# Second attention of a two-layer decoder: per-head weight and bias staging on GpSimd inside a five-engine streamed softmax pipeline

A Trainium2 kernel in raw Bass, reviewed for correctness before it was run.

## The reference

~~~python
import numpy as np
import jax
import jax.numpy as jnp
def _softmax(x, axis=-1):
    return jax.nn.softmax(x, axis=axis)
def _gelu(x):
    return jax.nn.gelu(x, approximate=True)
def _silu(x):
    return jax.nn.silu(x)
def _sigmoid(x):
    return jax.nn.sigmoid(x)
def _layernorm(x, axis=-1, eps=1e-05):
    m = jnp.mean(x, axis=axis, keepdims=True)
    v = jnp.var(x, axis=axis, keepdims=True)
    return (x - m) / jnp.sqrt(v + eps)
def _scatter_add(tgt, idx, src, axis=0):
    return tgt.at[idx].add(src)
def _segment_sum(src, seg, n):
    return jax.ops.segment_sum(src, seg, n)
kernel_name = 'mk_seq_preln_d2_jaxref_r8_9b059a'
def setup_inputs(seed: int=0):
    np.random.seed(seed)
    _w = jnp.asarray
    def _L0_attn_setup():
        import jax, jax.numpy as jnp
        import numpy as np
        B, S, D = (2, 256, 256)
        H = 16
        HD = D // H
        key = jax.random.key(seed)
        k1, k2, k3, k4, k5 = jax.random.split(key, 5)
        x = jax.random.normal(k1, (B, S, D), dtype=jnp.bfloat16)
        W_qkv = (jax.random.normal(k2, (D, 3 * D), dtype=jnp.float32) * (1.0 / np.sqrt(D))).astype(jnp.bfloat16)
        b_qkv = (jax.random.normal(k3, (3 * D,), dtype=jnp.float32) * 0.02).astype(jnp.bfloat16)
        W_out = (jax.random.normal(k4, (D, D), dtype=jnp.float32) * (1.0 / np.sqrt(D))).astype(jnp.bfloat16)
        b_out = (jax.random.normal(k5, (D,), dtype=jnp.float32) * 0.02).astype(jnp.bfloat16)
        return {'x': x, 'W_qkv': W_qkv, 'b_qkv': b_qkv, 'W_out': W_out, 'b_out': b_out}
    _L0_attn_in = _L0_attn_setup()
    def _L0_ffn_setup():
        import jax, jax.numpy as jnp
        import numpy as np
        TOP_K = 2
        key = jax.random.key(seed)
        k1, k2, k3, k4, k5 = jax.random.split(key, 5)
        B, S, H, O, E = (2, 128, 256, 256, 8)
        hidden_states = jax.random.normal(k1, (B, S, H), dtype=jnp.float32)
        router_w = jax.random.normal(k2, (O * E, H), dtype=jnp.float32) * 0.02
        router_b = jnp.zeros((O * E,), dtype=jnp.float32)
        expert_w = jax.random.normal(k3, (E, O, H), dtype=jnp.float32) * 0.02
        expert_b = jnp.zeros((E, O), dtype=jnp.float32)
        return {'hidden_states': hidden_states, 'router_w': router_w, 'router_b': router_b, 'expert_w': expert_w, 'expert_b': expert_b}
    _L0_ffn_in = _L0_ffn_setup()
    def _L1_attn_setup():
        import jax, jax.numpy as jnp
        import numpy as np
        import math
        B, S, H, Dh, Dr, HID, C = (2, 256, 16, 128, 64, 256, 64)
        def _linear(x, w, b):
            return x @ w.T + b
        def _rope(x):
            d = x.shape[-1]
            s = x.shape[2]
            inv_freq = 1.0 / 10000.0 ** (jnp.arange(0, d, 2, dtype=jnp.float32) / d)
            sinusoid = jnp.arange(s, dtype=jnp.float32)[:, None] * inv_freq[None, :]
            sin, cos = (jnp.sin(sinusoid), jnp.cos(sinusoid))
            x1 = x[..., 0::2]
            x2 = x[..., 1::2]
            rot = jnp.stack([x1 * cos - x2 * sin, x1 * sin + x2 * cos], axis=-1)
            return rot.reshape(x.shape)
        key = jax.random.key(seed)
        ks = jax.random.split(key, 9)
        sc = 0.02
        return {'x': jax.random.normal(ks[0], (B, S, HID), jnp.float32), 'd_kv_w': jax.random.normal(ks[1], (C, HID), jnp.float32) * sc, 'd_kv_b': jnp.zeros((C,), jnp.float32), 'u_k_w': jax.random.normal(ks[2], (H * Dh, C), jnp.float32) * sc, 'u_k_b': jnp.zeros((H * Dh,), jnp.float32), 'u_v_w': jax.random.normal(ks[3], (H * Dh, C), jnp.float32) * sc, 'u_v_b': jnp.zeros((H * Dh,), jnp.float32), 'd_q_w': jax.random.normal(ks[4], (C, HID), jnp.float32) * sc, 'd_q_b': jnp.zeros((C,), jnp.float32), 'u_q_w': jax.random.normal(ks[5], (H * Dh, C), jnp.float32) * sc, 'u_q_b': jnp.zeros((H * Dh,), jnp.float32), 'qr_w': jax.random.normal(ks[6], (H * Dr, C), jnp.float32) * sc, 'qr_b': jnp.zeros((H * Dr,), jnp.float32), 'out_w': jax.random.normal(ks[7], (HID, H * Dh), jnp.float32) * sc, 'out_b': jnp.zeros((HID,), jnp.float32)}
    _L1_attn_in = _L1_attn_setup()
    def _L1_ffn_setup():
        import jax, jax.numpy as jnp
        import numpy as np
        HIDDEN = 256
        INTER = 1024
        SCALE = 64.0
        def fwht(x):
            orig_shape = x.shape
            n = orig_shape[-1]
            x = x.reshape(-1, n)
            h = 1
            while h < n:
                x = x.reshape(-1, n // (2 * h), 2, h)
                a, b = (x[:, :, 0, :], x[:, :, 1, :])
                x = jnp.stack([a + b, a - b], axis=2).reshape(-1, n)
                h *= 2
            return (x / jnp.sqrt(jnp.asarray(n, x.dtype))).reshape(orig_shape)
        key = jax.random.key(seed)
        ks = jax.random.split(key, 8)
        inp = jax.random.normal(ks[0], (4, 256, HIDDEN), dtype=jnp.float32)
        SU_ug = jnp.where(jax.random.bernoulli(ks[1], 0.5, (HIDDEN,)), 1.0, -1.0).astype(jnp.float32)
        SU_dp = jnp.where(jax.random.bernoulli(ks[2], 0.5, (INTER,)), 1.0, -1.0).astype(jnp.float32)
        Wscale_ug = jax.random.uniform(ks[3], (2 * INTER,), jnp.float32, 0.5, 1.5)
        Wscale_dp = jax.random.uniform(ks[4], (HIDDEN,), jnp.float32, 0.5, 1.5)
        W_up = jax.random.normal(ks[5], (INTER, HIDDEN), dtype=jnp.float32) * 0.02
        W_gate = jax.random.normal(ks[6], (INTER, HIDDEN), dtype=jnp.float32) * 0.02
        W_down = jax.random.normal(ks[7], (HIDDEN, INTER), dtype=jnp.float32) * 0.02
        return {'input': inp, 'SU_ug': SU_ug, 'SU_dp': SU_dp, 'Wscale_ug': Wscale_ug, 'Wscale_dp': Wscale_dp, 'W_up': W_up, 'W_gate': W_gate, 'W_down': W_down}
    _L1_ffn_in = _L1_ffn_setup()
    _d = {'L0_attn_x': _L0_attn_in['x'], 'L0_attn_W_qkv': _L0_attn_in['W_qkv'], 'L0_attn_b_qkv': _L0_attn_in['b_qkv'], 'L0_attn_W_out': _L0_attn_in['W_out'], 'L0_attn_b_out': _L0_attn_in['b_out'], 'L0_ffn_router_w': _L0_ffn_in['router_w'], 'L0_ffn_router_b': _L0_ffn_in['router_b'], 'L0_ffn_expert_w': _L0_ffn_in['expert_w'], 'L0_ffn_expert_b': _L0_ffn_in['expert_b'], 'L1_attn_d_kv_w': _L1_attn_in['d_kv_w'], 'L1_attn_d_kv_b': _L1_attn_in['d_kv_b'], 'L1_attn_u_k_w': _L1_attn_in['u_k_w'], 'L1_attn_u_k_b': _L1_attn_in['u_k_b'], 'L1_attn_u_v_w': _L1_attn_in['u_v_w'], 'L1_attn_u_v_b': _L1_attn_in['u_v_b'], 'L1_attn_d_q_w': _L1_attn_in['d_q_w'], 'L1_attn_d_q_b': _L1_attn_in['d_q_b'], 'L1_attn_u_q_w': _L1_attn_in['u_q_w'], 'L1_attn_u_q_b': _L1_attn_in['u_q_b'], 'L1_attn_qr_w': _L1_attn_in['qr_w'], 'L1_attn_qr_b': _L1_attn_in['qr_b'], 'L1_attn_out_w': _L1_attn_in['out_w'], 'L1_attn_out_b': _L1_attn_in['out_b'], 'L1_ffn_SU_ug': _L1_ffn_in['SU_ug'], 'L1_ffn_SU_dp': _L1_ffn_in['SU_dp'], 'L1_ffn_Wscale_ug': _L1_ffn_in['Wscale_ug'], 'L1_ffn_Wscale_dp': _L1_ffn_in['Wscale_dp'], 'L1_ffn_W_up': _L1_ffn_in['W_up'], 'L1_ffn_W_gate': _L1_ffn_in['W_gate'], 'L1_ffn_W_down': _L1_ffn_in['W_down']}
    _x0 = _d['L0_attn_x']
    _d['L0_attn_x'] = jax.random.normal(jax.random.fold_in(jax.random.key(seed), 1), (1, 2048, 256), dtype=_x0.dtype)
    del _x0
    return _d
def reference(L0_attn_x, L0_attn_W_qkv, L0_attn_b_qkv, L0_attn_W_out, L0_attn_b_out, L0_ffn_router_w, L0_ffn_router_b, L0_ffn_expert_w, L0_ffn_expert_b, L1_attn_d_kv_w, L1_attn_d_kv_b, L1_attn_u_k_w, L1_attn_u_k_b, L1_attn_u_v_w, L1_attn_u_v_b, L1_attn_d_q_w, L1_attn_d_q_b, L1_attn_u_q_w, L1_attn_u_q_b, L1_attn_qr_w, L1_attn_qr_b, L1_attn_out_w, L1_attn_out_b, L1_ffn_SU_ug, L1_ffn_SU_dp, L1_ffn_Wscale_ug, L1_ffn_Wscale_dp, L1_ffn_W_up, L1_ffn_W_gate, L1_ffn_W_down):
    def _L0_attn_ref(x, W_qkv, b_qkv, W_out, b_out):
        import jax, jax.numpy as jnp
        import numpy as np
        B, S, D = (2, 256, 256)
        H = 16
        HD = D // H
        n_batch, n_tokens, _ = x.shape
        qkv = x @ W_qkv + b_qkv
        q, k, v = jnp.split(qkv, 3, axis=-1)
        q_h = q.reshape(n_batch, n_tokens, H, HD).transpose(0, 2, 1, 3)
        k_h = k.reshape(n_batch, n_tokens, H, HD).transpose(0, 2, 1, 3)
        v_h = v.reshape(n_batch, n_tokens, H, HD).transpose(0, 2, 1, 3)
        scale = jnp.asarray(np.sqrt(HD), dtype=x.dtype)
        coef = jnp.einsum('bhqd,bhkd->bhqk', q_h, k_h) / scale
        causal = jnp.tril(jnp.ones((n_tokens, n_tokens), dtype=bool))
        coef = jnp.where(causal[None, None], coef, jnp.asarray(-jnp.inf, dtype=coef.dtype))
        attn = jax.nn.softmax(coef, axis=-1)
        att_h = jnp.einsum('bhqk,bhkd->bhqd', attn, v_h)
        att = att_h.transpose(0, 2, 1, 3).reshape(n_batch, n_tokens, D)
        return att @ W_out + b_out
    def _L0_ffn_ref(hidden_states, router_w, router_b, expert_w, expert_b):
        import jax, jax.numpy as jnp
        import numpy as np
        TOP_K = 2
        B, S, H = hidden_states.shape
        E, O, _ = expert_w.shape
        T = B * S
        h = hidden_states.reshape(T, H)
        logits = (h @ router_w.T + router_b).reshape(T, O, E)
        probs = jax.nn.softmax(logits.astype(jnp.float32), axis=-1)
        w, sel = jax.lax.top_k(probs, TOP_K)
        w = w / jnp.sum(w, axis=-1, keepdims=True)
        w = w.astype(h.dtype)
        t_idx = jnp.arange(T)[:, None, None]
        c = jnp.zeros((T, E), dtype=h.dtype).at[t_idx, sel].add(w)
        expert_out = jnp.einsum('th,eoh->teo', h, expert_w) + expert_b[None, :, :]
        final = jnp.einsum('te,teo->to', c, expert_out)
        return final.reshape(B, S, O)
    def _L1_attn_ref(x, d_kv_w, d_kv_b, u_k_w, u_k_b, u_v_w, u_v_b, d_q_w, d_q_b, u_q_w, u_q_b, qr_w, qr_b, out_w, out_b):
        import jax, jax.numpy as jnp
        import numpy as np
        import math
        B, S, H, Dh, Dr, HID, C = (2, 256, 16, 128, 64, 256, 64)
        def _linear(x, w, b):
            return x @ w.T + b
        def _rope(x):
            d = x.shape[-1]
            s = x.shape[2]
            inv_freq = 1.0 / 10000.0 ** (jnp.arange(0, d, 2, dtype=jnp.float32) / d)
            sinusoid = jnp.arange(s, dtype=jnp.float32)[:, None] * inv_freq[None, :]
            sin, cos = (jnp.sin(sinusoid), jnp.cos(sinusoid))
            x1 = x[..., 0::2]
            x2 = x[..., 1::2]
            rot = jnp.stack([x1 * cos - x2 * sin, x1 * sin + x2 * cos], axis=-1)
            return rot.reshape(x.shape)
        b, s, _ = x.shape
        kv_c = _linear(x, d_kv_w, d_kv_b)
        k_c = _linear(kv_c, u_k_w, u_k_b).reshape(b, s, H, Dh)
        k_r = _linear(kv_c, qr_w, qr_b).reshape(b, s, H, Dr)
        v = _linear(kv_c, u_v_w, u_v_b).reshape(b, s, H, Dh)
        q_c_lat = _linear(x, d_q_w, d_q_b)
        q_c = _linear(q_c_lat, u_q_w, u_q_b).reshape(b, s, H, Dh)
        q_r = _linear(q_c_lat, qr_w, qr_b).reshape(b, s, H, Dr)
        q_r = _rope(q_r.transpose(0, 2, 1, 3)).transpose(0, 2, 1, 3)
        k_r = _rope(k_r.transpose(0, 2, 1, 3)).transpose(0, 2, 1, 3)
        q = jnp.concatenate([q_c, q_r], axis=-1)
        k = jnp.concatenate([k_c, k_r], axis=-1)
        scale = 1.0 / math.sqrt(Dh + Dr)
        scores = jnp.einsum('bqhd,bkhd->bhqk', q, k) * scale
        probs = jax.nn.softmax(scores, axis=-1)
        ctx = jnp.einsum('bhqk,bkhd->bqhd', probs, v).reshape(b, s, H * Dh)
        return _linear(ctx, out_w, out_b)
    def _L1_ffn_ref(input, SU_ug, SU_dp, Wscale_ug, Wscale_dp, W_up, W_gate, W_down):
        import jax, jax.numpy as jnp
        import numpy as np
        HIDDEN = 256
        INTER = 1024
        SCALE = 64.0
        def fwht(x):
            orig_shape = x.shape
            n = orig_shape[-1]
            x = x.reshape(-1, n)
            h = 1
            while h < n:
                x = x.reshape(-1, n // (2 * h), 2, h)
                a, b = (x[:, :, 0, :], x[:, :, 1, :])
                x = jnp.stack([a + b, a - b], axis=2).reshape(-1, n)
                h *= 2
            return (x / jnp.sqrt(jnp.asarray(n, x.dtype))).reshape(orig_shape)
        n = SU_ug.shape[0]
        x = input.reshape(-1, n)
        x = fwht(x * SU_ug) / SCALE
        x_up = x @ W_up.T * (Wscale_ug[:INTER] * SCALE)
        x_gate = x @ W_gate.T * (Wscale_ug[INTER:] * SCALE)
        x = jax.nn.silu(x_gate) * x_up
        x = fwht(x * SU_dp) / SCALE
        x = x @ W_down.T * (Wscale_dp * SCALE)
        return x.reshape(input.shape)
    x = L0_attn_x
    x = x + _L0_attn_ref(_layernorm(x, axis=-1), L0_attn_W_qkv, L0_attn_b_qkv, L0_attn_W_out, L0_attn_b_out)
    x = x + _L0_ffn_ref(_layernorm(x, axis=-1), L0_ffn_router_w, L0_ffn_router_b, L0_ffn_expert_w, L0_ffn_expert_b)
    x = x + _L1_attn_ref(_layernorm(x, axis=-1), L1_attn_d_kv_w, L1_attn_d_kv_b, L1_attn_u_k_w, L1_attn_u_k_b, L1_attn_u_v_w, L1_attn_u_v_b, L1_attn_d_q_w, L1_attn_d_q_b, L1_attn_u_q_w, L1_attn_u_q_b, L1_attn_qr_w, L1_attn_qr_b, L1_attn_out_w, L1_attn_out_b)
    x = x + _L1_ffn_ref(_layernorm(x, axis=-1), L1_ffn_SU_ug, L1_ffn_SU_dp, L1_ffn_Wscale_ug, L1_ffn_Wscale_dp, L1_ffn_W_up, L1_ffn_W_gate, L1_ffn_W_down)
    return x
_drawn_inputs = setup_inputs
def setup_inputs(seed=0):
    import zlib
    import numpy as np
    out = dict(_drawn_inputs(seed))
    spreads = {'L0_ffn_router_b': (0.0, 0.1),
     'L0_ffn_expert_b': (0.0, 0.1),
     'L1_attn_d_kv_b': (0.0, 0.1),
     'L1_attn_u_k_b': (0.0, 0.1),
     'L1_attn_u_v_b': (0.0, 0.1),
     'L1_attn_d_q_b': (0.0, 0.1),
     'L1_attn_u_q_b': (0.0, 0.1),
     'L1_attn_qr_b': (0.0, 0.1),
     'L1_attn_out_b': (0.0, 0.1)}
    factors = {}
    for name, (base, spread) in spreads.items():
        noise = np.random.default_rng([zlib.crc32(name.encode()), seed]).standard_normal(out[name].shape)
        drawn = base * np.exp(spread * noise) if base else spread * noise
        out[name] = jnp.asarray(drawn.astype(out[name].dtype))
    for name, factor in factors.items():
        out[name] = (out[name] * factor).astype(out[name].dtype)
    return out
~~~

## The kernel before

This version read memory that it had not written, or went out of bounds:

~~~text
RuntimeError: Attempt to read data for sbuf tensor beta (id: 77) accessed memory that's potentially conflicting with
  - ew1 (line 44, 
~~~

Parts that the change does not touch are left out, as marked.

~~~python
from contextlib import ExitStack
import concourse.bass as bass
import numpy as np
from concourse import mybir
F32 = mybir.dt.float32
BF16 = mybir.dt.bfloat16
F16 = mybir.dt.float16
F32R = mybir.dt.float32r
ACT = mybir.ActivationFunctionType
ALU = mybir.AluOpType
AX_X = mybir.AxisListType.X
P = 128
BANK = 512
EPS = 1e-5
MASKED = -1e30
class Chain:
    def __init__(self, sem):
        self.sem, self.n = sem, 0
    def next(self):
        self.n += 1
        return self.n
def walked(order):
# ... lines 23 to 28 left out
def decoder_two_layers(nc, x_in, wq0, bq0, wk0, bk0, wv, bv, wout, bout, rwT, ewT, eb3, c_pick,
# ... lines 30 to 32 left out
    T, D = x_in.shape[1], x_in.shape[2]
    NT, KD, NB = T // P, D // P, T // BANK
    NH, HD = 16, 16
    E, O = 8, D
    EO = E * O
    C, DH = 64, 128
    INTER = wupT.shape[1]
    NI = INTER // P
    pe, dve, act, pool, sp = nc.tensor, nc.vector, nc.scalar, nc.gpsimd, nc.sync
    top = ExitStack()
    def sb(ctx, name, shape, dt=F32):
        return ctx.enter_context(nc.sbuf_tensor(name, shape, dt))
    def sem(name):
        return top.enter_context(nc.semaphore(name))
    def eight_banks(ctx, use):
        single = [ctx.enter_context(nc.psum_tensor(f"{n}{use}", [P, w * BANK], F32))
# ... lines 49 to 121 left out
    def first_attention():
        L = ExitStack()
# ... lines 124 to 127 left out
        PAIRS, W = NH // 2, HD + 1
# ... lines 129 to 146 left out
        N = ExitStack()
# ... lines 148 to 150 left out
        M = ExitStack()
        PT = sb(M, "PT0", [P, 2, 4 * 3 * BANK + 10 * P], BF16)
# ... lines 153 to 171 left out
        LOADS, MOE_LOADS = 12 * 16, 4 * 16
# ... lines 173 to 518 left out
    def mixture():
        L = ExitStack()
# ... lines 521 to 697 left out
    def second_attention():
        nonlocal psS, psT, psO, psP, psTb, eight
        L = ExitStack()
        SCALE = float(DH + C) ** -0.5
        LIFT = 14.0
        KV_TOP = 1024.0
        latent, rotary = slice(C, 2 * C), slice(0, C)
        lat_hi = sb(L, "lat_hi", [P, T], F32R)
        lat_lo = sb(L, "lat_lo", [P, T], F32R)
        kv16 = sb(L, "kv16", [P, NT, 2 * C], F16)
        BT = sb(L, "BT", [P, NH, D])
        fold_hi = sb(L, "fold_hi", [C, NH, C], F32R)
        fold_lo = sb(L, "fold_lo", [C, NH, C], F32R)
        beta = sb(L, "beta", [P, NH])
        qr_hi = [sb(L, f"qr_hi{r}", [P, NH, C], F32R) for r in range(2)]
        qr_lo = [sb(L, f"qr_lo{r}", [P, NH, C], F32R) for r in range(2)]
        br = [sb(L, f"br{r}", [P, NH]) for r in range(2)]
        trig = sb(L, "trig", [P, 2, T])
        def fold_weights():
            N = ExitStack()
# ... lines 718 to 740 left out
            FIRST, MORE = 6 * 16, 13 * 16
            def sync():
# ... lines 743 to 747 left out
                for r, src in enumerate((qr1T, qr2T)):
                    for rows in (rotary, latent):
                        sp.dma_start(qr_s[r][rows, :, :], src).then_inc(loaded_more, 16)
                for r, src in enumerate((br1, br2)):
                    for rows in (rotary, latent):
                        sp.dma_start(br[r][rows, :], src).then_inc(loaded_more, 16)
                for rows in (rotary, latent):
                    sp.dma_start(trig[rows, :, :], c_trig.rearrange("r p n -> p r n")).then_inc(loaded_more, 16)
                sp.dma_start(outw_s[:, :, :], outwT.rearrange("(h p) n -> p h n", p=P)).then_inc(loaded_first, 16)
# ... lines 757 to 796 left out
            def vector():
# ... lines 798 to 803 left out
                dve.wait_ge(dve_step.sem, dve_step.next())
                dve.tensor_reduce(top_kv[latent, 0:1], latf[latent, :], AX_X, ALU.max, apply_absolute_value=True).then_inc(dve_step.sem, 1)
                dve.tensor_copy(lat_hi[:, :], latf[:, :]).then_inc(dve_step.sem, 1)
                dve_step.next()
                dve.wait_ge(dve_step.sem, dve_step.next())
                dve.tensor_scalar(kv_unit[latent, 0:1], top_kv[latent, 0:1], 1e-30, 1.0 / KV_TOP, ALU.max, ALU.mult).then_inc(dve_step.sem, 1)
                dve.wait_ge(dve_step.sem, dve_step.next())
                dve.tensor_copy(kv_unit[rotary, 0:1], kv_unit[latent, 0:1])
                dve.reciprocal(kv_unit[latent, 1:2], kv_unit[latent, 0:1]).then_inc(dve_step.sem, 1)
                dve.wait_ge(dve_step.sem, dve_step.next())
                dve.tensor_scalar(lats[latent, :], latf[latent, :], kv_unit[latent, 1:2], None, ALU.mult).then_inc(lat_split, 1)
                dve.tensor_tensor(lat_lo[:, :], latf[:, :], lat_hi[:, :].bitcast(F32), ALU.subtract).then_inc(lat_split, 1)
                for g in range(NT // 4):
# ... lines 817 to 856 left out
                dve.wait_ge(beta_ready, 1)
                dve.tensor_scalar(beta[latent, :], psP[0:C, 0:NH], -SCALE, None, ALU.mult).then_inc(dve_step.sem, 1)
                dve.wait_ge(dve_step.sem, dve_step.next())
            def scalar():
# ... lines 861 to 873 left out
        QS, RING = 6, 4
        HB = 2 * BANK
        BY_POOL = 256
        eight.close()
        banks = ExitStack()
        psS = banks.enter_context(nc.psum_tensor("psS6", [P, 3, HB], F32))
        psO = banks.enter_context(nc.psum_tensor("psOb", [P, BANK], F32))
        psP = banks.enter_context(nc.psum_tensor("psPb", [P, BANK], F32))
# ... lines 882 to 893 left out
        partsT = sb(L, "partsT", [P, RING, 2, HB // P, P], F16)
        beta_h = sb(L, "beta_h", [P, 1])
        cT = sb(L, "cT", [P, P])
        part = sb(L, "part", [P, D])
        lows = sb(L, "lows", [P, 2, 2])
        shift = sb(L, "shift", [P, 2])
        filled, weights_in = sem("b_filled"), sem("b_weights")
        piece_ready, rotated, folded, joined = sem("b_piece"), sem("b_rotated"), sem("b_folded"), sem("b_joined")
        score_ready, half_min, shift_ready, exp_done = sem("b_score"), sem("b_half_min"), sem("b_shift"), sem("b_exp")
# ... lines 903 to 906 left out
        TILES = NH * NT
# ... lines 908 to 927 left out
        def tensor():
            def project(head, piece):
# ... lines 930 to 935 left out
                if rotated_by(head, piece):
                    pe.wait_ge(rotated, rotated_by(head, piece))
                pe.wait_ge(weights_in, 11 * (head + 1))
                if kind < 2:
                    pe.matmul(psP[:, :], wr_lo[kind][:, :], lat_hi[:, cols], start=True, stop=False)
                    pe.matmul(psP[:, :], wr_hi[kind][:, :], lat_lo[:, cols], start=False, stop=False)
                    pe.matmul(psP[:, :], wr_hi[kind][:, :], lat_hi[:, cols], start=False, stop=True).then_inc(piece_ready, 1)
                else:
                    fl2, fh2 = (w[:, :, :].rearrange("p a n -> p (a n)") for w in (fl, fh))
                    pe.matmul(psP[:, :], fl2, lat_hi[0:C, cols], start=True, stop=False)
                    pe.matmul(psP[:, :], fh2, lat_lo[0:C, cols], start=False, stop=False)
                    pe.matmul(psP[:, :], fh2, lat_hi[0:C, cols], start=False, stop=True).then_inc(piece_ready, 1)
            def scores(n, g):
                if n >= TILES:
                    return
                head, i = divmod(n, NT)
                slot, b = q_slot(head, i // 4), head % 2
                q = slice((i % 4) * P, (i % 4 + 1) * P)
                if 2 * n + g >= 3:
                    pe.wait_ge(exp_done, 2 * n + g - 2)
                if i == 0 and g == 0:
                    pe.wait_ge(joined, 28 * (head + 1))
                for m in range(2):
                    bank = psS[:, (2 * n + g) % 3, m * BANK:(m + 1) * BANK]
                    k = slice((2 * g + m) * BANK, (2 * g + m + 1) * BANK)
                    pe.matmul(bank, q_lo[:, slot, q], k_hi[b][:, k], start=True, stop=False)
                    pe.matmul(bank, q_hi[:, slot, q], k_lo[b][:, k], start=False, stop=False)
                    ins = pe.matmul(bank, q_hi[:, slot, q], k_hi[b][:, k], start=False, stop=True)
                ins.then_inc(score_ready, 1)
            def context(n, g):
                if not 0 <= n < TILES:
                    return
                s = half_at(n, g)
                pe.wait_ge(landed[s], 16 * turns(n, g))
                if g == 0 and n:
                    pe.wait_ge(ctx_taken, n)
                for m in range(HB // P):
                    for half in range(2):
                        ins = pe.matmul(psO[:, 0:P], kv16[:, g * (HB // P) + m, :], partsT[:, s, half, m, :],
                                        start=(g == 0 and m == 0 and half == 0),
                                        stop=(g == 1 and m == HB // P - 1 and half == 1))
                ins.then_inc(pv_done, 1)
            def output(n, at):
                if n < 0:
                    return
                pe.wait_ge(ctx_taken, n + 1)
                rot_free, fold_free = bank_free(at)
                pe.wait_ge(rotated, rot_free)
                pe.wait_ge(folded, fold_free)
                if n:
                    pe.wait_ge(out_taken, n)
                pe.matmul(psP[:, 0:D], cT[:, :], BT[:, n // NT, :], start=True, stop=True).then_inc(out_ready, 1)
            pe.wait_ge(filled, 1)
            for piece in range(12):
                project(0, piece)
            scores(0, 0)
            scores(0, 1)
            for n in range(TILES + 2):
                scores(n + 1, 0)
                if n < TILES and piece_at(n) is not None:
                    project(n // NT + 1, piece_at(n))
                context(n - 2, 1)
                scores(n + 1, 1)
                output(n - 2, min(n, TILES - 1))
                context(n - 1, 0)
        def vector():
            for b in range(2):
                dve.tensor_copy(k_hi[b][latent, :], lat_hi[latent, :].bitcast(F32))
                dve.tensor_copy(k_lo[b][latent, :], lat_lo[latent, :].bitcast(F32)).then_inc(dve_step.sem, 1)
                dve.wait_ge(dve_step.sem, dve_step.next())
            for w in (*wr_hi, *wr_lo):
                ins = dve.tensor_scalar(w[:, :], ident[:, :], 0.0, None, ALU.mult)
            ins.then_inc(filled, 1)
            def rotate(head, piece):
                j, kind = divmod(piece, 3)
                cols = slice(j * BANK, (j + 1) * BANK)
                dve.wait_ge(piece_ready, 12 * head + piece + 1)
                if head or j:
                    dve.wait_ge(joined, 28 * head + 7 * (j - 1) + 6)
                dve.scalar_tensor_tensor(out=rot[kind][:, :], in0=psP[:, :], scalar=br[kind][:, head:head + 1],
                                         in1=trig[:, kind, cols], op0=ALU.add, op1=ALU.mult).then_inc(rotated, 1)
            def half(n, g):
                if n >= TILES:
                    return
                dve.wait_ge(score_ready, 2 * n + g + 1)
                if g == 0 and n >= 2:
                    dve.wait_ge(shift_ready, n - 1)
                dve.tensor_reduce(lows[:, n % 2, g:g + 1], psS[:, (2 * n + g) % 3, :], AX_X, ALU.min).then_inc(half_min, 1)
            def whole_min(n):
                if n >= TILES:
                    return
                dve.wait_ge(half_min, 2 * n + 2)
                if n >= 2:
                    dve.wait_ge(exp_done, 2 * n - 2)
                dve.tensor_scalar(shift[:, n % 2:n % 2 + 1], lows[:, n % 2, 0:1], lows[:, n % 2, 1:2],
                                  LIFT * float(np.log(2.0)), ALU.min, ALU.add).then_inc(shift_ready, 1)
            def low(n, g):
                if n >= TILES:
                    return
                s = half_at(n, g)
                dve.wait_ge(high_done, 2 * n + g + 1)
                dve.tensor_tensor(parts[:, s, 1, BY_POOL:HB], prob[:, g, BY_POOL:HB], parts[:, s, 0, BY_POOL:HB],
                                  ALU.subtract).then_inc(low_by_vector, 1)
            def take_context(n):
                if not 0 <= n < TILES:
                    return
                dve.wait_ge(pv_done, 2 * n + 2)
                if n:
                    dve.wait_ge(out_ready, n)
                dve.tensor_copy(cT[:, :], psO[:, 0:P]).then_inc(ctx_taken, 1)
            def invert(n):
                if n >= TILES:
                    return
                p = n % 2
                dve.wait_ge(exp_done, 2 * n + 2)
                if n >= 2:
                    dve.wait_ge(out_taken, n - 1)
                dve.reduce_sum(den[:, p, 2:3], den[:, p, 0:2], AX_X).then_inc(dve_step.sem, 1)
                dve.wait_ge(dve_step.sem, dve_step.next())
                dve.reciprocal(rden[:, p:p + 1], den[:, p, 2:3]).then_inc(inverted, 1)
            for piece in range(12):
                if piece % 3 < 2:
                    rotate(0, piece)
            half(0, 0)
            half(0, 1)
            whole_min(0)
            for n in range(TILES + 2):
                half(n + 1, 0)
                low(n, 0)
                if n < TILES and piece_at(n) is not None and piece_at(n) % 3 < 2:
                    rotate(n // NT + 1, piece_at(n))
                take_context(n - 2)
                half(n + 1, 1)
                whole_min(n + 1)
                low(n, 1)
                invert(n - 1) if n else None
            dve.wait_ge(out_added, TILES)
        def scalar():
            def fold(head, piece, halves_scored):
                j = piece // 3
                slot = q_slot(head, j)
                act.wait_ge(piece_ready, 12 * head + piece + 1)
                if head or j:
                    act.wait_ge(joined, 28 * head + 7 * j)
                act.wait_ge(weights_in, 11 * (head + 1))
                act.activation(whole[latent, :], psP[latent, :], ACT.Identity, bias=beta_h[latent, 0:1], scale=-SCALE)
                if halves_scored:
                    act.wait_ge(score_ready, halves_scored)
                act.activation(q_hi[latent, slot, :], psP[latent, :], ACT.Identity, bias=beta_h[latent, 0:1],
                               scale=-SCALE).then_inc(folded, 1)
            def exponential(n, g):
                if n >= TILES:
                    return
                p = n % 2
                if g == 0:
                    act.wait_ge(shift_ready, n + 1)
                    if n >= 2:
                        act.wait_ge(inverted, n - 1)
                if n:
                    act.wait_ge(low_by_vector, 2 * (n - 1) + g + 1)
                    act.wait_ge(low_by_pool, 2 * (n - 1) + g + 1)
                act.activation(prob[:, g, :], psS[:, (2 * n + g) % 3, :], ACT.Exp, bias=shift[:, p:p + 1], scale=-1.0,
                               accum_out=den[:, p, g:g + 1]).then_inc(exp_done, 1)
            def high(n, g):
                if n >= TILES:
                    return
                s = half_at(n, g)
                act.wait_ge(exp_done, 2 * n + g + 1)
                if turns(n, g) > 1:
                    act.wait_ge(landed[s], 16 * (turns(n, g) - 1))
                act.copy(parts[:, s, 0, :], prob[:, g, :]).then_inc(high_done, 1)
            def normalise(n):
                if n < 0:
                    return
                act.wait_ge(out_ready, n + 1)
                act.wait_ge(inverted, n + 1)
                if n:
                    act.wait_ge(out_added, n)
                act.activation(part[:, :], psP[:, 0:D], ACT.Copy, scale=rden[:, n % 2:n % 2 + 1]).then_inc(out_taken, 1)
            for piece in range(2, 12, 3):
                fold(0, piece, 0)
            for n in range(TILES + 2):
                exponential(n, 0)
                high(n, 0)
                if n < TILES and piece_at(n) is not None and piece_at(n) % 3 == 2:
                    fold(n // NT + 1, piece_at(n), 2 * (n + 1))
                exponential(n, 1)
                high(n, 1)
                normalise(n - 2)
        def gpsimd():
            def take_weights(head):
                if head:
                    pool.wait_ge(piece_ready, 12 * head)
                    pool.wait_ge(folded, 4 * head)
                done = 11 * head
                for r in range(2):
                    for w, src in ((wr_hi[r], qr_hi[r]), (wr_lo[r], qr_lo[r])):
                        for rows in (rotary, latent):
                            pool.tensor_copy(w[rows, rows], src[rows, head, :]).then_inc(weights_in, 1)
                            done += 1
                            pool.wait_ge(weights_in, done)
                for w, src in ((fh, fold_hi), (fl, fold_lo)):
                    pool.tensor_copy(w[:, :, :], src[:, head:head + 1, :].broadcast_to([C, 2, C])).then_inc(weights_in, 1)
                    done += 1
                    pool.wait_ge(weights_in, done)
                pool.tensor_copy(beta_h[:, :], beta[:, head:head + 1]).then_inc(weights_in, 1)
                pool.wait_ge(weights_in, done + 1)
            def join(head, piece, halves_scored):
                j, kind = divmod(piece, 3)
                cols, b, slot = slice(j * BANK, (j + 1) * BANK), head % 2, q_slot(head, j)
                done = 28 * head + 7 * j
                if kind == 1:
                    pool.wait_ge(rotated, 8 * head + 2 * j + 2)
                    if halves_scored:
                        pool.wait_ge(score_ready, halves_scored)
                    for rows, hi, lo in ((rotary, q_hi[rotary, slot, :], q_lo[rotary, slot, :]),
                                         (latent, k_hi[b][rotary, cols], k_lo[b][rotary, cols])):
                        for dst in (hi, whole[rotary, :]):
                            pool.tensor_tensor(dst, rot[0][rows, :], rot[1][rows, :], ALU.add).then_inc(joined, 1)
                            done += 1
                            pool.wait_ge(joined, done)
                        pool.tensor_tensor(lo, whole[rotary, :], hi.bitcast(F32), ALU.subtract).then_inc(joined, 1)
                        done += 1
                        pool.wait_ge(joined, done)
                elif kind == 2:
                    pool.wait_ge(folded, 4 * head + j + 1)
                    if halves_scored:
                        pool.wait_ge(score_ready, halves_scored)
                    pool.tensor_tensor(q_lo[latent, slot, :], whole[latent, :], q_hi[latent, slot, :].bitcast(F32),
                                       ALU.subtract).then_inc(joined, 1)
                    pool.wait_ge(joined, done + 7)
            def low(n, g):
                if n >= TILES:
                    return
                s = half_at(n, g)
                pool.wait_ge(high_done, 2 * n + g + 1)
                pool.tensor_tensor(parts[:, s, 1, 0:BY_POOL], prob[:, g, 0:BY_POOL], parts[:, s, 0, 0:BY_POOL],
                                   ALU.subtract).then_inc(low_by_pool, 1)
            def add(n):
                if n < 0:
                    return
                pool.wait_ge(out_taken, n + 1)
                pool.tensor_tensor(x2[:, n % NT, :], x2[:, n % NT, :], part[:, :], ALU.add).then_inc(out_added, 1)
                pool.wait_ge(out_added, n + 1)
            pool.wait_ge(filled, 1)
            take_weights(0)
            for piece in range(12):
                join(0, piece, 0)
            for n in range(TILES + 2):
                low(n, 0)
                add(n - 3)
                low(n, 1)
                if n < TILES and piece_at(n) is not None:
                    join(n // NT + 1, piece_at(n), 2 * (n + 1))
                if n < TILES and n % NT == 0 and n // NT + 1 < NH:
                    take_weights(n // NT + 1)
            add(TILES - 1)
        def sync():
            for n in range(TILES):
                for g in range(2):
                    s = half_at(n, g)
                    sp.wait_ge(low_by_vector, 2 * n + g + 1)
                    sp.wait_ge(low_by_pool, 2 * n + g + 1)
                    if turns(n, g) > 1:
                        sp.wait_ge(pv_done, 2 * n + g + 1 - RING)
                    sp.dma_start_transpose(partsT[:, s, :, :, :].rearrange("p a m q -> p (a m) q"),
                                           parts[:, s, :, :].rearrange("p a k -> p (a k)")).then_inc(landed[s], 16)
        vector()
        scalar()
        tensor()
        gpsimd()
        sync()
        nc.all_engine_barrier()
        banks.close()
        eight = ExitStack()
        psS, psT, psO, psP, psTb = eight_banks(eight, 1)
        L.close()
    def gated():
        L = ExitStack()
        hD = sb(L, "hD", [P, NT, D])
        hDT = [sb(L, f"hDT{q}", [P, KD, T], F32R) for q in range(2)]
        had = sb(L, "had", [P, 2, P])
        wug = sb(L, "wug", [P, 2, KD, INTER])
        wdn = sb(L, "wdn", [P, NI, D])
        wugH = [sb(L, f"wugH{q}", [P, 2, KD, INTER], F32R) for q in range(2)]
        wdnH = sb(L, "wdnH", [P, NI, D])
        su1 = sb(L, "su1", [P, KD])
        su2 = sb(L, "su2", [P, NI])
        wsc = sb(L, "wsc", [P, 2, NI])
        wsd = sb(L, "wsd", [P, D])
        y = sb(L, "y", [P, NI, BANK])
        sg = sb(L, "sg", [P, 2, BANK])
        ot = sb(L, "ot", [P, 2, D])
        loaded, stored = sem("f_loaded"), [sem(f"f_stored{b}") for b in range(2)]
        var_ready, root_ready, rows_ready = sem("f_var"), sem("f_root"), sem("f_rows")
        scales_ready = sem("f_scales")
        up_ready, up_high, up_low = sem("f_up_ready"), sem("f_up_high"), sem("f_up_low")
        butterflied, turned, h_high, h_low = sem("f_butterfly"), sem("f_turned"), sem("f_h_high"), sem("f_h_low")
        down_ready, down_taken = sem("f_down_ready"), sem("f_down_taken")
        gate_ready, silu_done, inner_done = sem("f_gate"), sem("f_silu"), sem("f_inner")
        out_ready, out_added = sem("f_out"), sem("f_out_added")
        LOADS = 8 * 16
        def minus(a, b):
            return bin(a & b).count("1") % 2
        halvings = [1 << s for s in range(NI.bit_length() - 1)]
        last, other = (wdn, wdnH) if len(halvings) % 2 == 0 else (wdnH, wdn)
        def sync():
            sp.dma_start(had[:, :, :], c_had.rearrange("s p n -> p s n")).then_inc(loaded, 16)
            for u, w in enumerate((wupT, wgateT)):
                sp.dma_start(wug[:, u, :, :], w.rearrange("(k p) n -> p k n", p=P)).then_inc(loaded, 16)
            sp.dma_start(wdn[:, :, :], wdownT.rearrange("(k p) n -> p k n", p=P)).then_inc(loaded, 16)
            sp.dma_start(su1[:, :], su_ug).then_inc(loaded, 16)
            sp.dma_start(su2[:, :], su_dp).then_inc(loaded, 16)
            sp.dma_start(wsc[:, :, :], ws_ug).then_inc(loaded, 16)
            sp.dma_start(wsd[:, :], ws_dp.partition_broadcast(P)).then_inc(loaded, 16)
            for t in range(NT):
                sp.wait_ge(out_added, t + 1)
                sp.dma_start(out[0, t * P:(t + 1) * P, :], ot[:, t % 2, :]).then_inc(stored[t % 2], 16)
            sp.wait_ge(stored[0], 16 * (NT // 2))
            sp.wait_ge(stored[1], 16 * (NT // 2))
        def tensor():
            pe.wait_ge(loaded, LOADS)
            n = 0
            for u in range(2):
                for k in range(KD):
                    for c in range(INTER // BANK):
                        bank = psS[:, (n % 4) * BANK:(n % 4 + 1) * BANK]
                        if n >= 4:
                            pe.wait_ge(up_low, n - 3)
                        for g in range(KD):
                            ins = pe.matmul(bank, had[:, minus(k, g), :], wug[:, u, g, c * BANK:(c + 1) * BANK],
                                            start=(g == 0), stop=(g == KD - 1))
                        ins.then_inc(up_ready, 1)
                        n += 1
            for g in range(KD * NT // 4):
                k, t0 = g // (NT // 4), 4 * (g % (NT // 4))
                if g >= 2:
                    pe.wait_ge(h_low, g - 1)
                for m in range(4):
                    pe.wait_ge(rows_ready, t0 + m + 1)
                    ins = pe.transpose(psT[g % 2][:, m * P:(m + 1) * P], hD[:, t0 + m, k * P:(k + 1) * P], ident[:, :])
                ins.then_inc(turned, 1)
            pe.wait_ge(butterflied, 2 * len(halvings))
            for i in range(NI):
                if i >= 2:
                    pe.wait_ge(down_taken, i - 1)
                pe.matmul((psO, psP)[i % 2][:, 0:D], had[:, 0, :], last[:, i, :],
                          start=True, stop=True).then_inc(down_ready, 1)
            pe.wait_ge(h_low, KD * NT // 4)
            pe.wait_ge(up_low, n)
            pe.wait_ge(down_taken, NI)
            for c in range(NB):
                toks = slice(c * BANK, (c + 1) * BANK)
                for m in range(NI):
                    b = m % 2
                    if c * NI + m >= 2:
                        pe.wait_ge(inner_done, c * NI + m - 1)
                    for u in range(2):
                        bank = psS[:, (2 * b + u) * BANK:(2 * b + u + 1) * BANK]
                        for s, (k, wp, hp) in enumerate((k, wp, hp) for k in range(KD) for wp, hp in ((1, 0), (0, 1), (0, 0))):
                            ins = pe.matmul(bank, wugH[wp][:, u, k, m * P:(m + 1) * P], hDT[hp][:, k, toks],
                                            start=(s == 0), stop=(s == 3 * KD - 1))
                    ins.then_inc(gate_ready, 1)
                pe.wait_ge(inner_done, (c + 1) * NI)
                for q in range(BANK // P):
                    t = c * (BANK // P) + q
                    if t >= 2:
                        pe.wait_ge(out_added, t - 1)
                    for m in range(NI):
                        ins = pe.matmul((psO, psP)[t % 2][:, 0:D], y[:, m, q * P:(q + 1) * P], other[:, m, :],
                                        start=(m == 0), stop=(m == NI - 1))
                    ins.then_inc(out_ready, 1)
        def vector():
            norm_vector(x2, hD, var_ready, root_ready, rows_ready)
            dve.wait_ge(loaded, LOADS)
            dve.tensor_scalar(su1[:, :], su1[:, :], float(D) ** -0.5, None, ALU.mult).then_inc(scales_ready, 1)
            dve.wait_ge(scales_ready, 1)
            dve.tensor_scalar(wsd[:, :], wsd[:, :], float(INTER) ** -0.5, None, ALU.mult).then_inc(dve_step.sem, 1)
            dve.wait_ge(dve_step.sem, dve_step.next())
            n = 0
            for u in range(2):
                for k in range(KD):
                    for c in range(INTER // BANK):
                        cols = slice(c * BANK, (c + 1) * BANK)
                        dve.wait_ge(up_high, n + 1)
                        dve.scalar_tensor_tensor(out=wugH[1][:, u, k, cols], in0=psS[:, (n % 4) * BANK:(n % 4 + 1) * BANK],
                                                 scalar=su1[:, k:k + 1], in1=wugH[0][:, u, k, cols].bitcast(F32),
                                                 op0=ALU.mult, op1=ALU.subtract).then_inc(up_low, 1)
                        n += 1
            for g in range(KD * NT // 4):
                k, t0 = g // (NT // 4), 4 * (g % (NT // 4))
                hi, lo = (part[:, k, t0 * P:(t0 + 4) * P] for part in hDT)
                dve.wait_ge(h_high, g + 1)
                dve.tensor_tensor(lo, psT[g % 2][:, :], hi.bitcast(F32), ALU.subtract).then_inc(h_low, 1)
            for i in range(NI):
                dve.wait_ge(down_ready, i + 1)
                dve.scalar_tensor_tensor(out=other[:, i, :], in0=(psO, psP)[i % 2][:, 0:D], scalar=su2[:, i:i + 1],
                                         in1=wsd[:, :], op0=ALU.mult, op1=ALU.mult).then_inc(down_taken, 1)
            for c in range(NB):
                for m in range(NI):
                    b = m % 2
                    dve.wait_ge(silu_done, c * NI + m + 1)
                    if m == 0 and c:
                        dve.wait_ge(out_ready, c * (BANK // P))
                    dve.scalar_tensor_tensor(out=y[:, m, :], in0=psS[:, 2 * b * BANK:(2 * b + 1) * BANK], scalar=wsc[:, 0, m:m + 1],
                                             in1=sg[:, b, :], op0=ALU.mult, op1=ALU.mult).then_inc(inner_done, 1)
# ... lines 1342 to 1395 left out
def kernel(**inputs):
# ... lines 1397 to 1400 left out
    T, D = a["L0_attn_x"].shape[1:]
    NH, HD, C, DH, E = 16, 16, 64, 128, 8
# ... lines 1403 to 1460 left out
    for name, v in lay.items():
        v = np.ascontiguousarray(v)
        arrays[f"in_{name}"] = v
        args.append(nc.dram_tensor(f"in_{name}", v.shape, mybir.dt.from_np(v.dtype), kind="ExternalInput").ap())
    out = nc.dram_tensor("out_x", (1, T, D), F32, kind="ExternalOutput").ap()
# ... lines 1466 to 1469 left out
~~~

## The change

The second attention streams 16 heads of 16 query tiles through all engines and stages each head's rotary weights, folded content weights and folded query bias before projecting it. The content query bias lives on the upper 64 partitions, because the content part of every query and key sits there. The change makes the per-head staging copy of that bias cover exactly those partitions, for both `beta` and `beta_h`. ScalarE then adds the bias while it evacuates the content projection.

~~~diff
--- before.py
+++ after.py
@@ -1137,9 +1137,9 @@
                 for w, src in ((fh, fold_hi), (fl, fold_lo)):
                     pool.tensor_copy(w[:, :, :], src[:, head:head + 1, :].broadcast_to([C, 2, C])).then_inc(weights_in, 1)
                     done += 1
                     pool.wait_ge(weights_in, done)
-                pool.tensor_copy(beta_h[:, :], beta[:, head:head + 1]).then_inc(weights_in, 1)
+                pool.tensor_copy(beta_h[latent, :], beta[latent, head:head + 1]).then_inc(weights_in, 1)
                 pool.wait_ge(weights_in, done + 1)
             def join(head, piece, halves_scored):
                 j, kind = divmod(piece, 3)
                 cols, b, slot = slice(j * BANK, (j + 1) * BANK), head % 2, q_slot(head, j)
~~~

## The check

The check is the build for the chip, then a run in the instruction-level simulator with its race detector on. The run must end, and the outputs must be finite and agree with the reference within bounds. The ways it can end:

A. it passes
B. a data race: two accesses to the same memory (SBUF, PSUM or DRAM) that nothing orders, a PSUM bank conflict among them
C. a semaphore race: a wait that different increments can meet, or an increment or clear that is not ordered with a wait and can change what the wait sees
D. deadlock or hang: instructions wait on each other for ever, whether the build finds the cycle, the simulator stops, or the run times out
E. NaN or inf turns up in an output or on the way
F. wrong values: finite, but they differ from the reference by more than the check allows
G. a read of memory that was never written or still holds another tile's data, or an access out of bounds
H. the build refuses the kernel: no space, an operand or instruction that the hardware rules do not allow, or a check of the builder such as low-precision accumulation
I. the chip stops the program with an error

## The review, before the run

Sizes: `NT` = 16, `NH` = 16, `TILES` = 256, `HB` = 1024, `latent` = partitions 64–127.

**The changed copy.** `beta` is written only by `dve.tensor_scalar(beta[latent, :], psP[0:C, 0:NH], ...)`, so partitions 0–63 hold old bytes of `ew1`. The new copy reads 64–127 only. Both readers of `beta_h` are `bias=beta_h[latent, 0:1]` in `fold`, so the unwritten lower half is never read. Source and destination both start at partition 64, as the earlier `w[rows, rows]` copies do for `latent`.

**Its ordering.**
- Pool waits `filled`, which DVE raises after writing `beta`.
- `weights_in` rises 8 + 2 + 1 = 11 times per head, matching `11 * (head + 1)` in `project` and `fold`.
- Overwriting `beta_h` waits `folded, 4 * head`, which is every fold of earlier heads. Overwriting `wr_*`, `fh` and `fl` waits `piece_ready, 12 * head`.

**Other half-written tensors.**
- `br`, `trig` and the `qr_s` inputs are loaded for both row halves.
- `whole[rotary]` is written by Pool and `whole[latent]` by ACT, each before its use.
- `k_hi` and `k_lo` get `latent` from DVE before `filled` and `rotary` from `join`.
- `wr_*` is zeroed before the diagonal blocks are copied in.
- `fh2` yields M = 128, so `psP[latent, :]` is written.
- The fill of `BT` is in lines not shown.

**Join counts.** Kind 1 increments `joined` 2 × 3 = 6 times and kind 2 once, so 7 per group and 28 per head. For `rotate` at a new head with j = 0, `28*head + 7*(j-1) + 6` is 28·head − 1. That follows the previous head's last use of `rot`. `fold` waits `28*head + 7*j`, which frees `whole[latent]`.

**Query slots.** Assuming `q_slot` is (4·head + j) mod 6, the next head's j = 2 and j = 3 reuse the slots of tiles 0–3 and 4–7. `score_ready >= 2*(n+1)` covers this if those pieces come no earlier than tiles 3 and 7. `piece_at` is not shown. It must also skip tile 15, where `scores(n+1, 0)` precedes `project`, and must give tile 0 no kind-1 or kind-2 piece, since there Pool's `join` precedes `take_weights`.

**Score banks.** Three halves of two banks are reused after `exp_done >= h - 2`, which is half h−3. Exp follows `shift_ready`, which follows both minima, so ACT and DVE do not read one half together. `psS`, `psO` and `psP` use 6 + 1 + 1 = 8 banks.

**Probability ring.** `high` waits for the old DMA through `landed[s]`. Both `low` paths wait `high_done`, and SP waits both lows. `partsT` is reused after `pv_done >= h - 3`, meaning half h−4 is consumed. `context` increments in half order, and each slot has its own DMA semaphore.

**Context and output.** `psO` waits `ctx_taken`, `cT` waits `out_ready`, `part` waits `out_added`, and `rden` waits `out_taken`. The loop of `TILES + 2` trips reaches context, output and normalise of tile 255. Pool finishes with `add(TILES - 1)`. A trip-by-trip walk of PE, ACT, DVE and Pool finds no cycle, given the `piece_at` conditions.

**psP.** `output` waits for rotated and folded pieces. The matching `out_taken` wait in `project` must be in the lines left out.

**Numerics.** The exponent peaks at 14·ln 2, so a probability is at most 16384 and fits fp16. Latents are scaled to at most 1024. High and low parts are kept on both sides. The content scores carry −SCALE in `fold`. The rotary half must get the same factor in lines not shown.

**Operands.** The join writing `k_hi[b][rotary, cols]` takes inputs at partition 64 and writes at 0. Both inputs share a quadrant. The earlier version built with the same instruction.

The least trusted place is everything after the first `take_weights(0)`. The earlier run stopped there, so the main loop rests on reading, including the helpers `piece_at`, `rotated_by` and `bank_free`, which are not shown.

Chances: A 63%, B 9%, C 2%, D 6%, E 2%, F 9%, G 6%, H 2%, I 1%.

Forecast: A

## The result

The version failed with a data race.

~~~text
RaceCondition: Serialization hazard (Pool instruction with Q7 core 4 reading SBUF partitions 64-79 then Pool instruction with Q7 core 0 reading SBUF partitions 64-79): the earlier instruction is Pool instruction #276 and engine Pool is only synchronized with Pool instructions through #275 when the current instruction issues; two Q7 cores both reading, or both writing, the same 16 SBUF partitions at the same time can corrupt data and hang the Pool engine (seen on trn2 hardware). Make the Pool engine wait for the earlier instruction's completion before it issues the current one.
Earlier instruction:
I-38382 :  PL TensorTensor wait:S[b_high]>=8 out=[dt.float16@parts_set+7168:[[8192, 128], [1, 256]]] in=[dt.float32@prob_set+1024:[[2048, 128], [1, 256]], dt.float16@parts_set+6144:[[8192, 128], [1, 256]]] op=AluOpType.subtract  update:S[b_low_p]++1
Current instruction:
I-38385 :  PL TensorTensor wait:S[b_score]>=8 out=[dt.float32r@q_lo_set+198656:[[3072, 64], [1, 512]]] in=[dt.float32@whole_set+32768:[[512, 64], [1, 512]], dt.float32@q_hi_set+198656:[[3072, 64], [1, 512]]] op=AluOpType.subtract  update:S[b_joined]++1
~~~

## The repair

A later version passed the same check. Against the failing version:

~~~diff
--- before.py
+++ after.py
@@ -1165,18 +1165,19 @@
                                        ALU.subtract).then_inc(joined, 1)
                     pool.wait_ge(joined, done + 7)
             def low(n, g):
                 if n >= TILES:
                     return
                 s = half_at(n, g)
                 pool.wait_ge(high_done, 2 * n + g + 1)
                 pool.tensor_tensor(parts[:, s, 1, 0:BY_POOL], prob[:, g, 0:BY_POOL], parts[:, s, 0, 0:BY_POOL],
                                    ALU.subtract).then_inc(low_by_pool, 1)
+                pool.wait_ge(low_by_pool, 2 * n + g + 1)
             def add(n):
                 if n < 0:
                     return
                 pool.wait_ge(out_taken, n + 1)
                 pool.tensor_tensor(x2[:, n % NT, :], x2[:, n % NT, :], part[:, :], ALU.add).then_inc(out_added, 1)
                 pool.wait_ge(out_added, n + 1)
             pool.wait_ge(filled, 1)
             take_weights(0)
             for piece in range(12):
~~~

## Why

The fault is two Pool instructions issued back to back with no wait on the first. In `gpsimd()`, `low` ends at `.then_inc(low_by_pool, 1)` and Pool never waits for that count. On some trips the next Pool instruction is the kind-2 branch of `join`, which works on `latent`, partitions 64–127 only.

The message fixes the trip:
- The earlier instruction waits `b_high` >= 8. `low` waits `2 * n + g + 1`, so n = 3 and g = 1.
- Its output offset 7168 is 3·2048 + 1024: ring slot 3, low part. Its `prob` offset 1024 is g = 1.
- The current instruction waits `b_score` >= 8, which is `2 * (n + 1)` at n = 3, so the head is 3 // 16 + 1 = 1.
- It writes `q_lo` at 198656 = 64·3072 + 2048: partition 64, slot 4.

In trip 3 Pool issues `low(3, 0)`, `add(0)`, `low(3, 1)` and then `join`. `add` waits for its own `out_added`, which fits "through #275". Nothing on Pool waits for `low(3, 1)`, #276, before the subtract.

The two waits in front of the kind-2 subtract do not help.
- `folded` comes from ScalarE, whose trip-3 `fold` precedes `exponential(3, 1)` and `high(3, 1)`. That last step is what raises `high_done` to 8.
- `score_ready` >= 8 is needed for the minima, hence for the shift, hence for that same exponential.

So both events stand ahead of `low(3, 1)` in the chain. The waits on `low_by_pool` are on ScalarE and SP, and none of them holds Pool back here.

`low` covers 128 partitions, so core 4 reads 64–79. The subtract starts at partition 64, and the message gives those partitions to core 0. Core 0 can finish its share of `low` and start on 64–79 while core 4 is still there. The two instructions share no tensor; the hazard lies in the partitions.

Other kinds of Pool neighbours in this `gpsimd()` do not show this pattern. `add` and the following `low` start at partition 0. Kind-1 joins and `take_weights` begin with a `rotary` instruction, which also starts at 0, and wait for it before touching `latent`. Kind-2 joins and `add` wait for their own increments.

The edit to the `beta_h` copy is not involved. It removes the read of unwritten rows of `beta`, and it has waits on both sides. `low` and `join` are untouched by it; the earlier version failed first on the read of `beta`, which `take_weights` makes before the loop.

The repair is one line at the end of `low`: `pool.wait_ge(low_by_pool, 2 * n + g + 1)`. `low` increments once per call in order, so the count after `low(n, g)` is exactly that number, 8 here. Pool cannot issue `join` until all cores have finished. This cures the fault, since it is the order that the message asks for, and it cannot block for ever, because Pool waits on an instruction already issued. The later version passed.

Only the g = 1 wait is needed for this hazard: after `low(n, 0)` come only instructions that start at partition 0, and the g = 1 wait covers both. Waiting only there, or only before the kind-2 subtract, was not run.

The run stopped at this hazard. The evidence does not show whether the two reads overlapped in simulated time or whether any value would have changed.

## On a chip

Harm on a chip is possible: the tool message says that two Q7 cores reading the same 16 partitions at once can corrupt data and hang the Pool engine, "seen on trn2 hardware". The Trainium skill's GPSIMD Engine Reference supports the missing order, since consecutive Pool instructions are no barrier between cores, but the harm from two readers and the assignment of 64–79 to core 0 rest on the message alone. No chip run of this kernel is shown.

## The review in hindsight

The review forecast A with 9% on B. The gap is at "Both `low` paths wait `high_done`, and SP waits both lows." The sentence is true, but it closed `low` by its consumers on other engines and did not ask what Pool issues next. Throughout, ordering was checked by shared bytes, and `low` and the kind-2 join share none.

The code gave a sign before any run. In `gpsimd()` the bodies of `take_weights`, `join` and `add` follow each Pool instruction with a Pool wait on its own count, even between independent copies such as the `rotary` and `latent` halves of `w[rows, rows]`. `low` is the only exception, and an instruction starting at partition 64 can follow it. The review noted start partitions only for the changed copy and for a quadrant check.

The GPSIMD page warns that Pool instructions do not order the cores. Its ownership rule, core k on 16k to 16k+15, would not by itself predict core 0 on 64–79, so the exact form was hard to derive. The place named as least trusted, everything after the first `take_weights(0)`, does contain the fault.

## What to carry to other kernels

On GpSimd, check each Pool instruction against every earlier Pool instruction that no Pool wait has yet covered, not only those that share data. If operands of the two that are both read, or both written, start at different partitions and cover common ones, Pool needs a wait on the first one's completion or an explicit drain, because the checker here appears to count cores from the start partition. Waits on other engines' semaphores between the two do not count unless they follow from the first instruction's completion. When one helper lacks the self-wait that all its siblings have, ask what can be issued right after it.
